# Layer-normalised expert feed-forward, multi-head attention and second expert feed-forward with residuals

A Trainium2 kernel in raw Bass, and a series of changes to it. Each change is traced through the code, then its result is given.

Tokens stay in `xt`; a `Norm` adds the previous layer's result through transposes in PSUM (the first has none to add), normalises, and transposes back for the matmuls (the last only adds). `ffn_pe` runs 32 units per layer (8 experts by 4 token groups): hidden sums in banks 0 to 3 are read by Gelu, and output sums in banks 4 to 7 are scaled by the vector engine and added to `acc` by GpSimd. Attention runs 32 steps per quad of heads: `scores` fill a ring of three bank pairs ahead of `products`, which accumulate in banks 6 and 7, and `outproj` sums take a turn in the same ring. Split steps use high and low parts in `RING` slots, while whole steps use the two slots of `efn` and `vsn`. The engines are ordered only by counted semaphores, many of which start at an offset such as `EXP0` or `AV0`.

## The inputs

The reference program's inputs, by name, type and shape:

~~~text
L0_attn_x: float32 [2, 1024, 128]
L0_attn_query_proj: float32 [16, 16, 128]
L0_attn_key_proj: float32 [16, 16, 128]
L0_attn_value_proj: float32 [16, 64, 128]
L0_attn_output_proj: float32 [128, 16, 64]
L0_ffn_Wr: float32 [128, 8]
L0_ffn_br: float32 [8]
L0_ffn_W1: float32 [8, 128, 512]
L0_ffn_b1: float32 [8, 512]
L0_ffn_W2: float32 [8, 512, 128]
L0_ffn_b2: float32 [8, 128]
~~~

## The kernel

This version passes the check below. Parts that the changes do not touch are left out, as marked.

~~~python
import concourse.bass as bass
from concourse import mybir
from contextlib import ExitStack
F32 = mybir.dt.float32
F32R = mybir.dt.float32r
ALU = mybir.AluOpType
ACT = mybir.ActivationFunctionType
AX = mybir.AxisListType
P = 128
D = 128
B, N = 2, 1024
TOK = B * N
NT = TOK // P
GR = TOK // 512
TPG = NT // GR
E, M = 8, 512
MC = M // P
H, KD, VD = 16, 16, 64
QUAD = 4
QUADS = H // QUAD
MT = N // P
LN_EPS = 1e-5
EPS = 1e-9
SCALE = float(KD) ** -0.5
PARTS = 4
C_ID, C_PRI = 0, P
C_W = P + E
def macaron_kernel(nc, x, cst, wqk, wv, wo, wr, br, w1, b1, w2, b2, out):
    ctx = ExitStack()
    with ctx:
        def sem(name):
            return ctx.enter_context(nc.semaphore(name))
        def sb(name, shape, dt, stack=ctx):
            return stack.enter_context(nc.sbuf_tensor(name, shape, dt))
        ps = ctx.enter_context(nc.psum_tensor("ps", [P, 8 * 512], F32))
        def bank(b, n=1):
            return ps[:, b * 512:(b + n) * 512]
# ... lines 38 to 79 left out
        RING = 4
        att = ExitStack()
        V = sb("V", [P, NT, H * VD], F32, att)
# ... lines 83 to 107 left out
        qkd = nc.dram_tensor("qk_parts", [2, H, 2, KD, TOK], F32, kind="Internal").ap()
        gd = [nc.dram_tensor(f"gates{f}", [P, P], F32, kind="Internal").ap() for f in range(2)]
# ... lines 110 to 115 left out
        class Norm:
            def __init__(self, k, src):
                self.k, self.src = k, src
                self.back = sem(f"n{k}_back")
                self.res = sem(f"n{k}_res")
                self.st = sem(f"n{k}_st")
                self.mv = sem(f"n{k}_mv")
                self.eps = sem(f"n{k}_eps")
                self.rstd = sem(f"n{k}_rstd")
                self.xn = sem(f"n{k}_xn")
                self.fwd = sem(f"n{k}_fwd")
                self.x32 = sem(f"n{k}_x32")
                self.hi = sem(f"n{k}_hi")
                self.lo = sem(f"n{k}_lo")
        norms = [Norm(0, None), Norm(1, acc), Norm(2, aT), Norm(3, acc)]
        def back_pe(pe, n, g):
            if g >= 2:
                pe.wait_ge(n.res, g - 1)
            for t in range(TPG):
                at = (g * TPG + t) * P
                last = nc.tensor.transpose(bank(g % 2)[:, t * P:(t + 1) * P], n.src[:, at:at + P], ident)
            last.then_inc(n.back, 1)
        def residual_dve(dve, n, g):
            dve.wait_ge(n.back, g + 1)
            xg = xt[:, g * TPG:(g + 1) * TPG, :]
            nc.vector.tensor_tensor(xg, xg, bank(g % 2).rearrange("p (t d) -> p t d", d=D), ALU.add).then_inc(n.res, 1)
        def forward_pe(pe, n, g):
            pe.wait_ge(n.xn, g + 1)
            if g >= 2:
                pe.wait_ge(n.lo, g - 1)
            for t in range(TPG):
                last = nc.tensor.transpose(bank(6 + g % 2)[:, t * P:(t + 1) * P], xn[:, g % 2, t, :], ident)
            last.then_inc(n.fwd, 1)
        def norm_pe(pe, n, F):
            for g in range(GR + 1):
                if n.k == 2 and g < 2:
                    pe.wait_ge(s_sum, B * QUADS * OUTS + SUM0 - 1 + g)
                    back_pe(pe, n, g + 2)
                if g < GR:
                    forward_pe(pe, n, g)
                if g > 0:
                    logits_pe(pe, F, g - 1)
# ... lines 158 to 163 left out
        def norm_act(act, n):
            for g in range(GR):
                high_act(act, n, g)
        def norm_pool(pool, n):
            for g in range(GR):
                r = rstd[:, g * TPG:(g + 1) * TPG]
                pool.wait_ge(n.mv, g + 1)
                nc.gpsimd.tensor_scalar(r, mv[:, g * TPG:(g + 1) * TPG, 1], LN_EPS, None, ALU.add).then_inc(n.eps, 1)
                pool.wait_ge(n.eps, g + 1)
                nc.gpsimd.tensor_tensor(r, r, mhalf[:, :], ALU.pow).then_inc(n.rstd, 1)
        def statistics_dve(dve, n, g):
            if n.src is None:
                dve.wait_ge(s_x[g], 16)
            else:
                residual_dve(dve, n, g)
                dve.wait_ge(n.res, g + 1)
            for t in range(g * TPG, (g + 1) * TPG):
                last = nc.vector.bn_stats(stats[:, t, :], xt[:, t, :])
            last.then_inc(n.st, 1)
            dve.wait_ge(n.st, g + 1)
            for t in range(g * TPG, (g + 1) * TPG):
                last = nc.vector.bn_aggr(mv[:, t, :], stats[:, t, :])
            last.then_inc(n.mv, 1)
        def scaled_dve(dve, n, g):
            dve.wait_ge(n.rstd, g + 1)
            if g >= 2:
                dve.wait_ge(n.fwd, g - 1)
            for t in range(TPG):
                a = g * TPG + t
                last = nc.vector.tensor_scalar(xn[:, g % 2, t, :], xt[:, a, :], mv[:, a, 0:1], rstd[:, a:a + 1],
                                               ALU.subtract, ALU.mult)
            last.then_inc(n.xn, 1)
        def low_dve(dve, n, g):
            cols = slice(g * 512, (g + 1) * 512)
            dve.wait_ge(n.hi, g + 1)
            nc.vector.tensor_tensor(xlo[:, cols], bank(6 + g % 2), xhi[:, cols].bitcast(F32),
                                    ALU.subtract).then_inc(n.lo, 1)
        def norm_dve(dve, n):
            done = 2 if n.k == 2 else 0
            for g in range(done, GR + 2):
                if g < GR:
                    statistics_dve(dve, n, g)
                if done <= g - 1 < GR:
                    scaled_dve(dve, n, g - 1)
                if g >= 2:
                    low_dve(dve, n, g - 2)
        class Ffn:
            def __init__(self, f, n):
                self.f, self.n = f, n
                self.logit = sem(f"f{f}_logit")
                self.sh = sem(f"f{f}_sh")
                self.ex = sem(f"f{f}_ex")
                self.lg = sem(f"f{f}_lg")
                self.chain = sem(f"f{f}_chain")
                self.g = sem(f"f{f}_g")
                self.gT = sem(f"f{f}_gT")
                self.gTs = sem(f"f{f}_gTs")
                self.gd = sem(f"f{f}_gd")
                self.acc0 = sem(f"f{f}_acc0")
                self.whi = sem(f"f{f}_whi")
                self.wready = sem(f"f{f}_wready")
                self.h = sem(f"f{f}_h")
                self.gelu = sem(f"f{f}_gelu")
                self.hi = sem(f"f{f}_hi")
                self.lo = sem(f"f{f}_lo")
                self.y = sem(f"f{f}_y")
                self.scaled = sem(f"f{f}_scaled")
                self.acc = sem(f"f{f}_acc")
                self.w = [sem(f"f{f}_w{u}") for u in range(2)]
                self.gb = [sem(f"f{f}_gb{u}") for u in range(2)]
                self.b1 = [sem(f"f{f}_b1{u}") for u in range(2)]
        ffns = [Ffn(0, norms[0]), Ffn(1, norms[2])]
        Y0 = A0 = 2
        S0 = L0 = 4
        SKEW = 3
        def load_expert(q, F, e, u):
            q.dma_start(w1raw[:, u, :], w1[bass.ds(e, 1), :, :].rearrange("a p n -> (a p) n")).then_inc(F.w[u], 16)
            q.dma_start(w2raw[:, u, :], w2[bass.ds(e, 1), :, :].rearrange("a p n -> (a p) n")).then_inc(F.w[u], 16)
        def load_gates(q, F, e, u):
            src = gd[F.f].rearrange("a b -> (a b)").rearrange("(e n) -> e n", e=E)[bass.ds(e, 1), :]
            q.dma_start(gb[:, u, :], src.broadcast_to([P, TOK])).then_inc(F.gb[u], 16)
        def load_bias(q, F, e, u):
            q.dma_start(b1_sb[:, u, :], b1[bass.ds(e, 1), :, :].rearrange("a p n -> (a p) n")).then_inc(F.b1[u], 16)
        def first_weights_sync(sp, F):
            for e in range(2):
# ... lines 249 to 263 left out
        def ffn_sync(sp, F):
# ... lines 265 to 269 left out
            with sp.Fori(0, E // 2 - 1) as i:
# ... lines 271 to 273 left out
                for u in range(2):
                    sp.wait_ge(F.gelu, i * 32 + 16 * (u + 1))
                    load_bias(sp, F, i * 2 + (u + 2), u)
                    sp.wait_ge(F.scaled, i * 8 + (S0 + 4 * (u + 1)))
                    load_gates(sp, F, i * 2 + (u + 2), u)
        def ffn_units(eng, body):
            body(0, True, False)
            with eng.Fori(1, E // 2 - 1) as i:
                body(i, False, False)
            body(E // 2 - 1, False, True)
        def next_expert(i, s):
            return s % GR == 0 and not (isinstance(i, int) and i == E // 2 - 1 and s >= GR)
        def logits_pe(pe, F, g):
            pe.wait_ge(F.n.x32, g + 1)
            for t in range(g * TPG, (g + 1) * TPG):
                last = nc.tensor.matmul(bank(5)[:, t * E:(t + 1) * E], xf[:, t * P:(t + 1) * P], wr_sb[:, :],
                                        start=True, stop=True)
            last.then_inc(F.logit, 1)
        def ffn_pe(pe, F):
            pe.wait_ge(F.n.lo, GR)
            def hidden(i, s, mc):
                u, tt = (s // GR) % 2, s % GR
                if tt == 0 and mc == 0:
                    pe.wait_ge(F.wready, i * 2 + (s // GR + 1))
                if not (isinstance(i, int) and i == 0 and s == 0):
                    pe.wait_ge(F.gelu, i * 32 + (4 * s + mc - 3))
                w = slice(mc * P, (mc + 1) * P)
                cols = slice(tt * 512, (tt + 1) * 512)
                nc.tensor.matmul(bank(mc), w1lo[:, u, w], xhi[:, cols], start=True, stop=False)
                nc.tensor.matmul(bank(mc), w1hi[:, u, w], xlo[:, cols], start=False, stop=False)
                nc.tensor.matmul(bank(mc), w1hi[:, u, w], xhi[:, cols], start=False, stop=True).then_inc(F.h, 1)
            def output(i, s, mc):
                u, tt = s // GR, s % GR
                if mc == 0:
                    pe.wait_ge(F.scaled, i * 8 + (s + S0 - 3))
                pe.wait_ge(F.lo, i * 32 + (4 * s + mc + 1 + L0))
                w = slice(mc * D, (mc + 1) * D)
                y = bank(4 + s % 4)
                nc.tensor.matmul(y, w2lo[:, u, w], hhi[:, s % 2, mc, :], start=(mc == 0), stop=False)
                nc.tensor.matmul(y, w2hi[:, u, w], hlo[:, s % 2, mc, :], start=False, stop=False)
                last = nc.tensor.matmul(y, w2hi[:, u, w], hhi[:, s % 2, mc, :], start=False, stop=(mc == MC - 1))
                if mc == MC - 1:
                    last.then_inc(F.y, 1)
            for mc in range(MC):
                hidden(0, 0, mc)
            def body(i, first, last):
                for s in range(2 * GR):
                    if first and s == 2:
                        pe.wait_ge(F.g, 1)
                        nc.tensor.transpose(bank(7)[:, 0:P], gte[:, :, :].rearrange("p e t -> p (e t)"),
                                            ident).then_inc(F.gT, 1)
                    for mc in range(MC):
                        if not (last and s == 2 * GR - 1):
                            hidden(i, s + 1, mc)
                        if first and s == 3 and mc == 0:
                            pe.wait_ge(F.gTs, 1)
                        output(i, s, mc)
            ffn_units(pe, body)
        def ffn_act(act, F):
            act.wait_ge(F.sh, 1)
            nc.scalar.activation(pr[:, :, :], pr[:, :, :], ACT.Exp).then_inc(F.ex, 1)
            def front(i, s):
                u = s // GR % 2
                if s % GR == 0:
                    act.wait_ge(F.b1[u], i * 16 + (s // (2 * GR) + 1) * 16)
                for mc in range(MC):
                    act.wait_ge(F.h, i * 32 + (4 * s + mc + 1))
                    act.wait_ge(F.lo, i * 32 + (4 * s + mc + 1))
                    nc.scalar.activation(hf[:, mc, :], bank(mc), ACT.Gelu,
                                         bias=b1_sb[:, u, mc:mc + 1]).then_inc(F.gelu, 1)
            def back(i, s):
                if next_expert(i, s):
                    u = (s // GR + 1) % 2
                    e = i * 2 + s // GR
                    act.wait_ge(F.y, e * 4 + Y0)
                    act.wait_ge(F.w[u], (i + (s // GR + 1) // 2) * 32 + 32)
                    high_weights(F, u)
            def body(i, first, last):
                for s in range(2 * GR):
                    if not (last and s == 2 * GR - 1):
                        front(i, s + 1)
                    back(i, s)
            front(0, 0)
            ffn_units(act, body)
        def ffn_pool(pool, F):
            nc.gpsimd.memset(acc[:, :], 0.0).then_inc(F.acc0, 1)
            if F.f == 0:
                first_weights_pool(pool, F)
                att_weights_pool(pool)
            def body(i, first, last):
                for s in range(2 * GR):
                    tt = s % GR
                    pool.wait_ge(F.scaled, i * 8 + (s + 1 + S0))
                    a = acc[:, tt * 512:(tt + 1) * 512]
                    nc.gpsimd.tensor_tensor(a, a, ysc[:, s % 2, :], ALU.add).then_inc(F.acc, 1)
                    if tt == GR - 2 and not last:
                        pool.wait_ge(F.whi, i * 2 + (s // GR + 3))
                        low_weights(F, s // GR)
# ... lines 372 to 375 left out
        def ffn_dve(dve, F):
# ... lines 377 to 393 left out
                def linked():
                    dve.wait_ge(F.chain, count[0])
                def over(t):
                    return t.unsqueeze(2).broadcast_to([P, NT, E])
# ... lines 398 to 450 left out
            def front(i, s, gates=iter(())):
                dve.wait_ge(F.y, i * 8 + (s + Y0 - 1))
                for mc in range(MC):
                    dve.wait_ge(F.gelu, i * 32 + (4 * s + mc + 1))
                    nc.vector.tensor_copy(hhi[:, s % 2, mc, :], hf[:, mc, :]).then_inc(F.hi, 1)
                    next(gates, None)
                    dve.wait_ge(F.hi, i * 32 + (4 * s + mc + 1))
                    nc.vector.tensor_tensor(hlo[:, s % 2, mc, :], hf[:, mc, :], hhi[:, s % 2, mc, :].bitcast(F32),
                                            ALU.subtract).then_inc(F.lo, 1)
                    next(gates, None)
            def back(i, s):
                u, tt = s // GR, s % GR
                if tt == 0:
                    dve.wait_ge(F.gb[u], i * 16 + 16)
                dve.wait_ge(F.y, i * 8 + (s + 1 + Y0))
                dve.wait_ge(F.acc, i * 8 + (s + A0 - 1))
                nc.vector.scalar_tensor_tensor(ysc[:, s % 2, :], bank(4 + s % 4), b2_sb[:, bass.ds(i * 2 + u, 1)],
                                               gb[:, u, tt * 512:(tt + 1) * 512], ALU.add,
                                               ALU.mult).then_inc(F.scaled, 1)
            def body(i, first, last):
                for s in range(2 * GR):
                    if not (last and s + SKEW >= 2 * GR):
                        front(i, s + SKEW)
                    back(i, s)
            gates = router()
            for _ in range(3):
                next(gates)
            for s in range(SKEW):
                front(0, s, gates)
            for _ in gates:
                pass
            dve.wait_ge(F.gT, 1)
            nc.vector.tensor_copy(gT[:, :], bank(7)[:, 0:P]).then_inc(F.gTs, 1)
            ffn_units(dve, body)
# ... lines 485 to 504 left out
        s_rs = sem("s_rs")
        s_vsh = sem("s_vsh")
        s_vsl = sem("s_vsl")
        s_vsn = sem("s_vsn")
        s_av = sem("s_av")
        s_avh = sem("s_avh")
        s_o = sem("s_o")
        s_op = sem("s_op")
        s_sum = sem("s_sum")
        EXP0, LO0, AV0, O0, OP0, SUM0 = 3, RING, 8, 2, 4, 3
        STEPS = 4 * MT
        PST = 2 * MT
        CYCLE = 4
        WHOLE = [1]
        SPLIT = [r for r in range(CYCLE) if r not in WHOLE]
        def step(i, b, s):
            return i * STEPS + (b * QUADS * STEPS + s)
        def kind(s):
            return WHOLE if s % CYCLE in WHOLE else SPLIT
        def is_whole(s):
            return kind(s) is WHOLE
        def nth(i, b, s):
            n, per_quad = len(kind(s)), STEPS // CYCLE * len(kind(s))
            return i * per_quad + (b * QUADS * per_quad + s // CYCLE * n + kind(s).index(s % CYCLE))
        def slot_of(s):
            return nth(0, 0, s) % (2 if is_whole(s) else RING)
        def wait_slot(eng, i, b, s):
            used = s - 1
            while kind(used) is not kind(s) or slot_of(used) != slot_of(s):
                used -= 1
            eng.wait_ge(s_av, step(i, b, used + (AV0 + 1)))
        LEAD = 6
        OUTS = STEPS // MT
        def ring_slot(s):
            r = s % STEPS
            return (r + sum(x < r for x in range(LEAD % MT, STEPS, MT))) % 3
        OUT_SLOT = (LEAD % MT + 1) % 3
        def out_bank(i, b, s):
            very_last = isinstance(i, int) and b == B - 1 and s == STEPS + MT - 1
            return 2 * (ring_slot(STEPS - 1) if very_last else OUT_SLOT)
        def out_number(i, b, s):
            return i * OUTS + (b * QUADS * OUTS + (s + 1) // MT - 2)
        ROTATED = range(MT, STEPS + MT)
        def quads(eng, b, body):
            with eng.Fori(0, QUADS - 1) as i:
                body(i, b)
            body(QUADS - 1, b)
        def placed(i, b, s):
            if s >= STEPS and isinstance(i, int) and i == QUADS - 1:
                i, b, s = 0, b + 1, s - STEPS
            return (i, b, s) if b < B else None
        def head(i, b, h):
            return i * 4 + (b * H + h)
        UNITS = [(what, hg, g) for g in range(GR) for what in range(2) for hg in range(2)]
        def att_sync(sp):
            def load_pair(b, j, u):
                cols = slice(b * N, (b + 1) * N)
                for hh in range(2):
                    for part in range(2):
                        rows = slice(hh * 64 + 2 * part * KD, hh * 64 + 2 * (part + 1) * KD)
                        src = qkd[0, bass.ds(j * 2 + hh, 1), part, :, cols].broadcast_to([2, KD, N])
                        sp.dma_start(qs[rows, u, :].bitcast(F32), src).then_inc(s_pair[u], 16)
                    rows = slice(hh * 64, hh * 64 + PARTS * KD)
                    src = qkd[1, bass.ds(j * 2 + hh, 1), :, :, cols].rearrange("a c k n -> (a c k) n")
                    src = src.unsqueeze(0).broadcast_to([2, 2 * KD, N])
                    sp.dma_start(ks[rows, u, hh, :].bitcast(F32), src).then_inc(s_pair[u], 16)
            def load_wo(j, u):
                for part in range(2):
                    sp.dma_start(wo_sb[part * VD:(part + 1) * VD, 2 * u:2 * u + 2, :],
                                 wo[bass.ds(j * 2, 2), :, :].rearrange("a v d -> v a d")).then_inc(s_wo[u], 16)
            def load_values(b, j, u):
                src = V[:, b * MT:(b + 1) * MT, bass.ds(j * (2 * VD), 2 * VD)]
                sp.dma_start(vq[:, u, :, :], src).then_inc(s_vq[u], 16)
            def stage(n):
                what, hg, g = UNITS[n]
# ... lines 580 to 601 left out
            def body(i, b):
                wrapped = isinstance(i, int)
                if wrapped and b == B - 1:
                    return
                for u in range(2):
                    sp.wait_ge(s_s, step(i, b, (u + 1) * PST))
                    if wrapped:
                        load_pair(b + 1, u, u)
                    else:
                        load_pair(b, i * 2 + (u + 2), u)
                    sp.wait_ge(s_av, step(i, b, (u + 1) * PST + AV0))
                    if wrapped:
                        load_values(b + 1, u, u)
                    else:
                        load_values(b, i * 2 + (u + 2), u)
                for u in range(2):
                    sp.wait_ge(s_op, out_number(i, b, (2 * u + 3) * MT - 1) + (1 + OP0))
                    load_wo(u if wrapped else i * 2 + (u + 2), u)
            for b in range(B):
                quads(sp, b, body)
        def att_pe(pe):
            n = norms[1]
            for g in range(3):
                back_pe(pe, n, g)
            forward_pe(pe, n, 0)
            back_pe(pe, n, 3)
            forward_pe(pe, n, 1)
            pe.wait_ge(s_wlo, 2)
            def values(unit):
                t, half = divmod(unit, 2)
                if unit >= 2:
                    pe.wait_ge(s_va, unit - 1)
                w = slice(half * 512, (half + 1) * 512)
                cols = slice(t * P, (t + 1) * P)
                o = bank(4 + unit % 2)
                nc.tensor.matmul(o, xlo[:, cols], wvhi[:, w], start=True, stop=False)
                nc.tensor.matmul(o, xhi[:, cols], wvlo[:, w], start=False, stop=False)
                nc.tensor.matmul(o, xhi[:, cols], wvhi[:, w], start=False, stop=True).then_inc(s_v, 1)
            for u, (what, hg, g) in enumerate(UNITS):
                if what == 0 and hg == 0:
# ... lines 642 to 648 left out
                nc.tensor.matmul(o, wqkhi[:, w], xlo[:, cols], start=False, stop=False)
                nc.tensor.matmul(o, wqkhi[:, w], xhi[:, cols], start=False, stop=True).then_inc(s_qk, 1)
                values(u)
                if u % 4 == 1 and g < 2:
# ... lines 653 to 657 left out
            def scores(i, b, s):
                if placed(i, b, s) is None:
                    return
                i, b, s = placed(i, b, s)
                p, r = divmod(s, PST)
                hh, m = divmod(r, MT)
                if r == 0:
                    pe.wait_ge(s_pair[p % 2], i * 96 + ((b * QUADS + p // 2) * 96 + 96))
                behind = (s - LEAD) % MT
                if behind == 3:
                    pe.wait_ge(s_sum, out_number(i, b, s - LEAD - 4) + (1 + SUM0))
                else:
                    back = 2 if behind in (1, 2) else 3
                    pe.wait_ge(s_exp, step(i, b, s + (EXP0 + 1 - back)))
                slot = ring_slot(s)
                for half in range(2):
                    last = nc.tensor.matmul(bank(2 * slot + half), ks[:, p % 2, hh, m * P:(m + 1) * P],
                                            qs[:, p % 2, half * 512:(half + 1) * 512], start=True, stop=True)
                last.then_inc(s_s, 1)
            def products(i, b, s):
                if placed(i, b, s) is None:
                    return
                i, b, s = placed(i, b, s)
                r = s % MT
                if is_whole(s):
                    pe.wait_ge(s_exp, step(i, b, s + (1 + EXP0)))
                    pe.wait_ge(s_vsn, nth(i, b, s) + 1)
                else:
                    pe.wait_ge(s_lo, nth(i, b, s) + (1 + LO0))
                    pe.wait_ge(s_vsl, nth(i, b, s) + 1)
                for half in range(2):
                    cols = slice(half * 512, (half + 1) * 512)
                    if r == 0:
                        pe.wait_ge(s_o, head(i, b, s // MT) * 2 + (half + 1))
                    if is_whole(s):
                        n = slot_of(s)
                        last = nc.tensor.matmul(bank(6 + half)[0:VD, :], vsn[:, n, :], efn[:, n, cols],
                                                start=False, stop=False)
                    else:
                        n = slot_of(s)
                        nc.tensor.matmul(bank(6 + half), vs[:, n, :], elo[:, n, cols], start=(r == 0), stop=False)
                        last = nc.tensor.matmul(bank(6 + half), vs[:, n, :], ehi[:, n, cols],
                                                start=False, stop=(r == MT - 1))
                    if half == 0 and r == MT - 1:
                        last.then_inc(s_avh, 1)
                last.then_inc(s_av, 1)
            def outproj(i, b, s):
                p, half = divmod((s + 1) // MT - 2, 2)
                n = out_number(i, b, s)
                used = s + LEAD - 1
                while placed(i, b, used) is None or 2 * ring_slot(used) != out_bank(i, b, s):
                    used -= 1
                pe.wait_ge(s_exp, step(i, b, used + (1 + EXP0)))
                pe.wait_ge(s_o, head(i, b, 2 * p + 1) * 2 + (half + 1 + O0))
                pe.wait_ge(s_wo[p], i * 32 + (b * QUADS + 1) * 32)
                for hh in range(2):
                    last = nc.tensor.matmul(bank(out_bank(i, b, s)), wo_sb[:, 2 * p + hh, :],
                                            oT[:, 2 * p + hh, half * 512:(half + 1) * 512],
                                            start=(hh == 0), stop=(hh == 1))
                last.then_inc(s_op, 1)
            def pe_step(i, b, s, out):
                if s % MT != 0:
                    scores(i, b, s + LEAD)
                products(i, b, s)
                if s % MT == MT - 1:
                    scores(i, b, s + LEAD + 1)
                if s % MT == 0 and out:
                    outproj(i, b, s - 1)
            for s in range(LEAD + 1):
                scores(0, 0, s)
            for s in range(MT + 1):
                pe_step(0, 0, s, False)
            def body(i, b):
                last = isinstance(i, int) and b == B - 1
                for s in ROTATED:
                    if last and s + 1 == STEPS - 1:
                        pe.wait_ge(s_exp, step(i, b, STEPS - 1 + EXP0))
                        for g in range(2):
                            back_pe(pe, norms[2], g)
                    pe_step(i, b, s + 1, True)
            for b in range(B):
                quads(pe, b, body)
        def att_weights_sync(sp):
            sp.dma_start(wqkraw[:, :], wqk).then_inc(s_wqk, 16)
            sp.dma_start(wvraw[:, :], wv).then_inc(s_wv, 16)
# ... lines 743 to 752 left out
        def att_act(act):
            for g in range(2):
                high_act(act, norms[1], g)
            def values(unit):
                t, half = divmod(unit, 2)
                act.wait_ge(s_v, unit + 1)
                nc.scalar.activation(V[:, t, half * 512:(half + 1) * 512], bank(4 + unit % 2),
                                     ACT.Copy).then_inc(s_va, 1)
# ... lines 761 to 769 left out
            for unit in range(len(UNITS), 2 * NT):
                values(unit)
            nc.scalar.activation(mark[:, 12:13], ident[:, 0:1], ACT.Copy).then_inc(s_exp, EXP0)
            def exps(i, b, s):
                at = placed(i, b, s)
                if at:
                    i1, b1, s1 = at
                    c = s1 % 8
                    act.wait_ge(s_max, step(i1, b1, s1 + 1))
                    if is_whole(s1):
                        wait_slot(act, i1, b1, s1)
                        e = efn[:, slot_of(s1), :]
                    else:
                        act.wait_ge(s_lo, nth(i1, b1, s1) + 1)
                        e = ef[:, slot_of(s1), :]
                    nc.scalar.activation(e, bank(2 * ring_slot(s1), 2), ACT.Exp, bias=nmax[:, c:c + 1],
                                         accum_out=esum[:, c:c + 1]).then_inc(s_exp, 1)
                if s > 0 and not is_whole(s - 1):
                    i1, b1, s1 = placed(i, b, s - 1)
                    act.wait_ge(s_exp, step(i1, b1, s1 + (1 + EXP0)))
                    wait_slot(act, i1, b1, s1)
                    n = slot_of(s1)
                    nc.scalar.activation(ehi[:, n, :], ef[:, n, :], ACT.Copy).then_inc(s_hi, 1)
            exps(0, 0, 0)
            for u in range(4):
                act.wait_ge(s_st[u], 32 * len(UNITS) // 4)
            def body(i, b):
                for s in range(STEPS):
                    exps(i, b, s + 1)
            for b in range(B):
                quads(act, b, body)
        def att_dve(dve):
            n = norms[1]
            statistics_dve(dve, n, 0)
            statistics_dve(dve, n, 1)
            scaled_dve(dve, n, 0)
            statistics_dve(dve, n, 2)
            scaled_dve(dve, n, 1)
            low_dve(dve, n, 0)
            statistics_dve(dve, n, 3)
            low_dve(dve, n, 1)
            scaled_dve(dve, n, 2)
            for u, (what, hg, g) in enumerate(UNITS):
                dve.wait_ge(s_qkhi, u + 1)
# ... lines 814 to 818 left out
                if u % 4 == 2 and g < 2:
                    low_dve(dve, n, g + 2)
            nc.vector.memset(mark[:, 8:9], 0.0).then_inc(s_av, AV0)
            nc.vector.memset(mark[:, 9:10], 0.0).then_inc(s_lo, LO0)
            nc.vector.memset(mark[:, 10:11], 0.0).then_inc(s_op, OP0)
            nc.vector.memset(mark[:, 11:12], 0.0).then_inc(s_o, O0)
            nc.vector.memset(mark[:, 13:14], 0.0).then_inc(s_sum, SUM0)
            def front(i, b, s):
                at = placed(i, b, s)
                if at:
                    i1, b1, s1 = at
                    dve.wait_ge(s_s, step(i1, b1, s1 + 1))
                    nc.vector.tensor_reduce(nmax[:, s1 % 8:s1 % 8 + 1], bank(2 * ring_slot(s1), 2), AX.X, ALU.max,
                                            negate=True).then_inc(s_max, 1)
                def values(i, b, s):
                    h = s // MT
                    return vq[:, h // 2 % 2, s % MT, h % 2 * VD:(h % 2 + 1) * VD]
                one = placed(i, b, s - 1) if s >= 1 else None
                two = placed(i, b, s - 2) if s >= 2 else None
                if one:
                    i1, b1, s1 = one
                    c = s1 % 8
                    dve.wait_ge(s_exp, step(i1, b1, s1 + (1 + EXP0)))
                    nc.vector.reciprocal(rsum[:, c:c + 1], esum[:, c:c + 1]).then_inc(s_rs, 1)
                if two and not is_whole(two[2]):
                    i2, b2, s2 = two
                    c, n = s2 % 8, slot_of(s2)
                    dve.wait_ge(s_vsh, nth(i2, b2, s2) + 1)
                    nc.vector.scalar_tensor_tensor(vs[:, n, VD:2 * VD], values(i2, b2, s2), rsum[:, c:c + 1],
                                                   vs[:, n, 0:VD].bitcast(F32), ALU.mult,
                                                   ALU.subtract).then_inc(s_vsl, 1)
                if one:
                    c = s1 % 8
                    wait_slot(dve, i1, b1, s1)
                    dve.wait_ge(s_rs, step(i1, b1, s1 + 1))
                    if s1 % PST == 0:
                        p1 = s1 // PST
                        dve.wait_ge(s_vq[p1 % 2], i1 * 16 + (b1 * QUADS + p1 // 2 + 1) * 16)
                    if is_whole(s1):
                        dst, done = vsn[:, slot_of(s1), :], s_vsn
                    else:
                        dst, done = vs[:, slot_of(s1), 0:VD], s_vsh
                    nc.vector.tensor_scalar(dst, values(i1, b1, s1), rsum[:, c:c + 1], None,
                                            ALU.mult).then_inc(done, 1)
            AHEAD = 5
            def dve_step(i, b, s, out):
                if s % MT > 2:
                    front(i, b, s + AHEAD)
                if s % MT == MT - 1:
                    at = placed(i, b, s)
                    if at:
                        i1, b1, s1 = at
                        h = s1 // MT
                        dve.wait_ge(s_op, out_number(i1, b1, (h // 2 * 2 + 3 - QUAD) * MT - 1) + (1 + OP0))
                        for half in range(2):
                            if half == 0:
                                dve.wait_ge(s_avh, head(i1, b1, h + 1))
                            else:
                                dve.wait_ge(s_av, step(i1, b1, s1 + (1 + AV0)))
                            nc.vector.tensor_copy(oT[:, h % QUAD, half * 512:(half + 1) * 512],
                                                  bank(6 + half)).then_inc(s_o, 1)
                    for k in range(3):
                        front(i, b, s + AHEAD + 1 + k)
                    if out:
                        n, half = out_number(i, b, s), (s + 1) // MT % 2
                        dve.wait_ge(s_op, n + (1 + OP0))
                        dve.wait_ge(s_sum, n + SUM0)
                        a = aT[:, b * N + half * 512:b * N + (half + 1) * 512]
                        nc.vector.tensor_tensor(a, a, bank(out_bank(i, b, s)), ALU.add).then_inc(s_sum, 1)
            for s in range(AHEAD + 3):
                front(0, 0, s)
            for s in range(MT):
                dve_step(0, 0, s, False)
            def body(i, b):
                last = isinstance(i, int) and b == B - 1
                for s in ROTATED:
                    if last and s == STEPS - 1:
                        for g in range(2):
                            statistics_dve(dve, norms[2], g)
                    if last and s == STEPS + MT - 1:
                        for g in range(2):
                            scaled_dve(dve, norms[2], g)
                    dve_step(i, b, s, True)
            dve.wait_ge(s_a0, 1)
            for b in range(B):
                quads(dve, b, body)
        def att_pool(pool):
            nc.gpsimd.memset(aT[:, :], 0.0).then_inc(s_a0, 1)
            for u in range(4):
                pool.wait_ge(s_st[u], 32 * len(UNITS) // 4)
            def body(i, b):
                for s in range(STEPS):
                    if not is_whole(s):
                        n = slot_of(s)
                        pool.wait_ge(s_hi, nth(i, b, s) + 1)
                        wait_slot(pool, i, b, s)
                        nc.gpsimd.tensor_tensor(elo[:, n, :], ef[:, n, :], ehi[:, n, :].bitcast(F32),
                                                ALU.subtract).then_inc(s_lo, 1)
# ... lines 917 to 920 left out
        def _(sp):
            sp.dma_start(xt[:, 0:TPG, :], x_v[0]).then_inc(s_x[0], 16)
            sp.dma_start(consts[:, :], cst).then_inc(s_cst, 16)
            for g in range(1, GR):
                sp.dma_start(xt[:, g * TPG:(g + 1) * TPG, :], x_v[g]).then_inc(s_x[g], 16)
            sp.dma_start(wr_sb[:, :], wr).then_inc(s_cst, 16)
            sp.dma_start(br_sb[:, :], br.unsqueeze(0).broadcast_to([P, E])).then_inc(s_cst, 16)
            sp.dma_start(b2_sb[:, :], b2).then_inc(s_cst, 16)
            first_weights_sync(sp, ffns[0])
            att_weights_sync(sp)
            ffn_sync(sp, ffns[0])
            att_sync(sp)
            for u in range(2):
                sp.wait_ge(s_vq[u], 16 * QUADS * B)
            first_weights_sync(sp, ffns[1])
            sp.wait_ge(s_sum, B * QUADS * OUTS + SUM0)
            for u in range(4):
                sp.wait_ge(s_st[u], 32 * len(UNITS) // 4)
            ffn_sync(sp, ffns[1])
            for g in range(GR):
                sp.wait_ge(norms[3].res, g + 1)
                sp.dma_start(out_v[g], xt[:, g * TPG:(g + 1) * TPG, :]).then_inc(s_out, 16)
            sp.wait_ge(s_out, 16 * GR)
            for F in ffns:
                sp.wait_ge(F.gd, 16)
        @block.gpsimd
        def _(pool):
            nc.gpsimd.memset(mhalf[:, :], -0.5).then_inc(s_fill, 1)
            pool.wait_ge(s_fill, 1)
            nc.gpsimd.memset(ks[:, :, :, :].bitcast(F32), 0.0).then_inc(s_k0, 1)
            norm_pool(pool, norms[0])
            ffn_pool(pool, ffns[0])
            norm_pool(pool, norms[1])
            att_pool(pool)
            first_weights_pool(pool, ffns[1])
            norm_pool(pool, norms[2])
            ffn_pool(pool, ffns[1])
        @block.scalar
        def _(act):
            act.wait_ge(s_cst, 64)
            first_weights_act(act, ffns[0])
            norm_act(act, norms[0])
            att_weights_act(act)
            ffn_act(act, ffns[0])
            att_act(act)
            first_weights_act(act, ffns[1])
            norm_act(act, norms[2])
            ffn_act(act, ffns[1])
        @block.vector
        def _(dve):
            dve.wait_ge(s_cst, 64)
            norm_dve(dve, norms[0])
            ffn_dve(dve, ffns[0])
            att_dve(dve)
            norm_dve(dve, norms[2])
            ffn_dve(dve, ffns[1])
            for g in range(GR):
                residual_dve(dve, norms[3], g)
        @block.tensor
        def _(pe):
            pe.wait_ge(s_cst, 64)
            norm_pe(pe, norms[0], ffns[0])
            ffn_pe(pe, ffns[0])
            pe.wait_ge(ffns[0].acc, A0 + GR * E)
            att_pe(pe)
            norm_pe(pe, norms[2], ffns[1])
            ffn_pe(pe, ffns[1])
            pe.wait_ge(ffns[1].acc, A0 + GR * E)
            for g in range(GR):
                back_pe(pe, norms[3], g)
def kernel(L0_attn_x, L0_attn_query_proj, L0_attn_key_proj, L0_attn_value_proj, L0_attn_output_proj,
           L0_ffn_Wr, L0_ffn_br, L0_ffn_W1, L0_ffn_b1, L0_ffn_W2, L0_ffn_b2):
    import numpy as np
    import concourse.bacc as bacc
    from concourse.bass_utils import run_bass_kernel_spmd
    query = np.asarray(L0_attn_query_proj).reshape(KD, H, D).transpose(1, 0, 2)
    key = np.asarray(L0_attn_key_proj)
    consts = np.zeros((P, C_W), np.float32)
    consts[:, C_ID:C_ID + P] = np.eye(P)
    consts[:, C_PRI:] = E - np.arange(E)
    arrays = {
        "x": L0_attn_x,
        "cst": consts,
        "wqk": np.concatenate([query.reshape(H * KD, D), key.reshape(H * KD, D)]).T,
        "wv": np.asarray(L0_attn_value_proj).reshape(H * VD, D).T,
        "wo": np.asarray(L0_attn_output_proj).transpose(1, 2, 0),
        "wr": L0_ffn_Wr,
        "br": L0_ffn_br,
        "w1": L0_ffn_W1,
        "b1": np.asarray(L0_ffn_b1).reshape(E, MC, P).transpose(0, 2, 1),
        "w2": np.asarray(L0_ffn_W2).reshape(E, MC, P, D).transpose(0, 2, 1, 3).reshape(E, P, MC * D),
        "b2": np.asarray(L0_ffn_b2).T,
    }
    nc = bacc.Bacc("TRN2", target_bir_lowering=False, num_devices=1)
    feed, args = {}, []
    for name, a in arrays.items():
        a = np.ascontiguousarray(a)
        feed[f"in_{name}"] = a
        args.append(nc.dram_tensor(f"in_{name}", a.shape, F32, kind="ExternalInput").ap())
    args.append(nc.dram_tensor("out_0", (B, N, D), F32, kind="ExternalOutput").ap())
    macaron_kernel(nc, *args)
    return run_bass_kernel_spmd(nc, [feed], core_ids=[0]).results[0]["out_0"]
~~~

## The check

Each version is built for the chip and then run in the instruction-level simulator with its race detector on. The run must end, and the outputs must be finite and agree with the reference within bounds. A version can fail by a data race (a PSUM bank conflict among them), a semaphore race, a deadlock, NaN or inf, wrong values, a read of memory that it has not written, or a refusal by the build. The simulator fills memory that was never written with NaN and refuses most reads of bytes that still belong to an earlier tile.

## Change 1, to the kernel above

~~~diff
--- before.py
+++ after.py
@@ -128,17 +128,20 @@
                 self.hi = sem(f"n{k}_hi")
                 self.lo = sem(f"n{k}_lo")
         norms = [Norm(0, None), Norm(1, acc), Norm(2, aT), Norm(3, acc)]
+        def back_bank(n, g):
+            return g % 2 if n.k == 2 else (4, 5, 0, 1)[g]
         def back_pe(pe, n, g):
-            if g >= 2:
+            if n.k == 2 and g >= 2:
                 pe.wait_ge(n.res, g - 1)
             for t in range(TPG):
                 at = (g * TPG + t) * P
-                last = nc.tensor.transpose(bank(g % 2)[:, t * P:(t + 1) * P], n.src[:, at:at + P], ident)
+                last = nc.tensor.transpose(bank(back_bank(n, g))[:, t * P:(t + 1) * P], n.src[:, at:at + P], ident)
             last.then_inc(n.back, 1)
         def residual_dve(dve, n, g):
             dve.wait_ge(n.back, g + 1)
             xg = xt[:, g * TPG:(g + 1) * TPG, :]
-            nc.vector.tensor_tensor(xg, xg, bank(g % 2).rearrange("p (t d) -> p t d", d=D), ALU.add).then_inc(n.res, 1)
+            nc.vector.tensor_tensor(xg, xg, bank(back_bank(n, g)).rearrange("p (t d) -> p t d", d=D),
+                                    ALU.add).then_inc(n.res, 1)
         def forward_pe(pe, n, g):
             pe.wait_ge(n.xn, g + 1)
             if g >= 2:
@@ -208,8 +211,8 @@
                 if g >= 2:
                     low_dve(dve, n, g - 2)
         class Ffn:
-            def __init__(self, f, n):
-                self.f, self.n = f, n
+            def __init__(self, f, n, after):
+                self.f, self.n, self.after = f, n, after
                 self.logit = sem(f"f{f}_logit")
                 self.sh = sem(f"f{f}_sh")
                 self.ex = sem(f"f{f}_ex")
@@ -232,7 +235,7 @@
                 self.w = [sem(f"f{f}_w{u}") for u in range(2)]
                 self.gb = [sem(f"f{f}_gb{u}") for u in range(2)]
                 self.b1 = [sem(f"f{f}_b1{u}") for u in range(2)]
-        ffns = [Ffn(0, norms[0]), Ffn(1, norms[2])]
+        ffns = [Ffn(0, norms[0], norms[1]), Ffn(1, norms[2], norms[3])]
         Y0 = A0 = 2
         S0 = L0 = 4
         SKEW = 3
@@ -329,6 +332,10 @@
                             pe.wait_ge(F.gTs, 1)
                         output(i, s, mc)
             ffn_units(pe, body)
+            pe.wait_ge(F.gelu, GR * E * MC)
+            for g in range(GR):
+                pe.wait_ge(F.acc, A0 + GR * (E - 1) + g + 1)
+                back_pe(pe, F.after, g)
         def ffn_act(act, F):
             act.wait_ge(F.sh, 1)
             nc.scalar.activation(pr[:, :, :], pr[:, :, :], ACT.Exp).then_inc(F.ex, 1)
@@ -533,7 +540,7 @@
             while kind(used) is not kind(s) or slot_of(used) != slot_of(s):
                 used -= 1
             eng.wait_ge(s_av, step(i, b, used + (AV0 + 1)))
-        LEAD = 6
+        LEAD = 5
         OUTS = STEPS // MT
         def ring_slot(s):
             r = s % STEPS
@@ -621,11 +628,8 @@
                 quads(sp, b, body)
         def att_pe(pe):
             n = norms[1]
-            for g in range(3):
-                back_pe(pe, n, g)
-            forward_pe(pe, n, 0)
-            back_pe(pe, n, 3)
-            forward_pe(pe, n, 1)
+            for g in range(2):
+                forward_pe(pe, n, g)
             pe.wait_ge(s_wlo, 2)
             def values(unit):
                 t, half = divmod(unit, 2)
@@ -730,7 +734,7 @@
             def body(i, b):
                 last = isinstance(i, int) and b == B - 1
                 for s in ROTATED:
-                    if last and s + 1 == STEPS - 1:
+                    if last and s + 1 == STEPS - 2:
                         pe.wait_ge(s_exp, step(i, b, STEPS - 1 + EXP0))
                         for g in range(2):
                             back_pe(pe, norms[2], g)
@@ -860,7 +864,7 @@
                         dst, done = vs[:, slot_of(s1), 0:VD], s_vsh
                     nc.vector.tensor_scalar(dst, values(i1, b1, s1), rsum[:, c:c + 1], None,
                                             ALU.mult).then_inc(done, 1)
-            AHEAD = 5
+            AHEAD = 4
             def dve_step(i, b, s, out):
                 if s % MT > 2:
                     front(i, b, s + AHEAD)
@@ -981,13 +985,9 @@
             pe.wait_ge(s_cst, 64)
             norm_pe(pe, norms[0], ffns[0])
             ffn_pe(pe, ffns[0])
-            pe.wait_ge(ffns[0].acc, A0 + GR * E)
             att_pe(pe)
             norm_pe(pe, norms[2], ffns[1])
             ffn_pe(pe, ffns[1])
-            pe.wait_ge(ffns[1].acc, A0 + GR * E)
-            for g in range(GR):
-                back_pe(pe, norms[3], g)
 def kernel(L0_attn_x, L0_attn_query_proj, L0_attn_key_proj, L0_attn_value_proj, L0_attn_output_proj,
            L0_ffn_Wr, L0_ffn_br, L0_ffn_W1, L0_ffn_b1, L0_ffn_W2, L0_ffn_b2):
     import numpy as np
~~~

The change moves the `back_pe` transposes of `norms[1]` and `norms[3]` into `ffn_pe` on four banks, lowers `LEAD` to 5 and `AHEAD` to 4, and issues the `norms[2]` transposes one step earlier. Two things are to be checked: whether `F.acc` and `F.gelu` cover every reader of banks 4, 5, 0 and 1, and whether `outproj` sums in bank 0 are read before `norms[2]` transposes land there.

`pe.wait_ge(F.gelu, GR * E * MC)` waits for 128, the number of Gelu reads of banks 0 to 3. Outputs use `bank(4 + s % 4)`, so units 28 and 29 are the last in banks 4 and 5. `A0 + GR * (E - 1) + g + 1` counts the adds through unit 28 + g, and each add waits on `F.scaled`, which follows the vector read. All four banks are covered.

With `LEAD = 5`, `OUT_SLOT` is (5 + 1) % 3 = 0, so every `outproj` but the very last writes bank 0. In the last quad, number 29 is issued at step 24, and the `norms[2]` transposes stand before step 30. Their `s_exp` wait, 258, covers exponentials through local step 30. `dve_step` 23 runs fronts 28, 29 and 30, and only then the `tensor_tensor` that reads number 29.

Product 29 waits on `s_vsn` from front 30, still ahead of that read. The `s_sum` wait of `scores` 32 is skipped, because `placed` returns None. So the group 0 transpose can write bank 0 while the vector engine reads it: a data race.

Verdict: it fails with a data race.

Result: the version failed with a data race.

~~~text
PsumBankConflict: PSUM bank conflict (core 0): PE WRITE(ps) and the earlier DVE READ(ps) both use PSUM bank 0, partitions 0-31, and nothing orders them: the earlier instruction is DVE instruction #1494 and engine PE is only synchronized with DVE instructions through #1493. Two engines may not access one 2048-byte PSUM bank within the same 32-partition quadrant at the same time, reads included and whether or not their bytes overlap (here partitions 0-127 on DVE and 0-127 on PE): the bank is one single-ported RAM per partition and the hardware does not arbitrate. On trn2 the NEFF runs to completion and NRT reports TRAINIUM_NC_ERROR_TYPE_PSUM_COLLISION (NRT_EXEC_COMPLETED_WITH_ERR, code 1004), a colliding read can return corrupted data and a colliding Activation or DVE write is mostly dropped; measured for every pairing of a PE write, an Activation read or write and a DVE read or write in one block, clean across quadrants and across banks. Order the two with a semaphore wait, or put them on different banks. (neuron-cc's scheduler fences such pairs, in a pass concourse does not run; Tile serializes the accesses to each PSUM bank.)
[cut]
~~~

## Change 2, to the kernel above

~~~diff
--- before.py
+++ after.py
@@ -128,17 +128,20 @@
                 self.hi = sem(f"n{k}_hi")
                 self.lo = sem(f"n{k}_lo")
         norms = [Norm(0, None), Norm(1, acc), Norm(2, aT), Norm(3, acc)]
+        def back_bank(n, g):
+            return g % 2 if n.k == 2 else (4, 5, 0, 1)[g]
         def back_pe(pe, n, g):
-            if g >= 2:
+            if n.k == 2 and g >= 2:
                 pe.wait_ge(n.res, g - 1)
             for t in range(TPG):
                 at = (g * TPG + t) * P
-                last = nc.tensor.transpose(bank(g % 2)[:, t * P:(t + 1) * P], n.src[:, at:at + P], ident)
+                last = nc.tensor.transpose(bank(back_bank(n, g))[:, t * P:(t + 1) * P], n.src[:, at:at + P], ident)
             last.then_inc(n.back, 1)
         def residual_dve(dve, n, g):
             dve.wait_ge(n.back, g + 1)
             xg = xt[:, g * TPG:(g + 1) * TPG, :]
-            nc.vector.tensor_tensor(xg, xg, bank(g % 2).rearrange("p (t d) -> p t d", d=D), ALU.add).then_inc(n.res, 1)
+            nc.vector.tensor_tensor(xg, xg, bank(back_bank(n, g)).rearrange("p (t d) -> p t d", d=D),
+                                    ALU.add).then_inc(n.res, 1)
         def forward_pe(pe, n, g):
             pe.wait_ge(n.xn, g + 1)
             if g >= 2:
@@ -208,8 +211,8 @@
                 if g >= 2:
                     low_dve(dve, n, g - 2)
         class Ffn:
-            def __init__(self, f, n):
-                self.f, self.n = f, n
+            def __init__(self, f, n, after):
+                self.f, self.n, self.after = f, n, after
                 self.logit = sem(f"f{f}_logit")
                 self.sh = sem(f"f{f}_sh")
                 self.ex = sem(f"f{f}_ex")
@@ -232,7 +235,7 @@
                 self.w = [sem(f"f{f}_w{u}") for u in range(2)]
                 self.gb = [sem(f"f{f}_gb{u}") for u in range(2)]
                 self.b1 = [sem(f"f{f}_b1{u}") for u in range(2)]
-        ffns = [Ffn(0, norms[0]), Ffn(1, norms[2])]
+        ffns = [Ffn(0, norms[0], norms[1]), Ffn(1, norms[2], norms[3])]
         Y0 = A0 = 2
         S0 = L0 = 4
         SKEW = 3
@@ -329,6 +332,10 @@
                             pe.wait_ge(F.gTs, 1)
                         output(i, s, mc)
             ffn_units(pe, body)
+            pe.wait_ge(F.gelu, GR * E * MC)
+            for g in range(GR):
+                pe.wait_ge(F.acc, A0 + GR * (E - 1) + g + 1)
+                back_pe(pe, F.after, g)
         def ffn_act(act, F):
             act.wait_ge(F.sh, 1)
             nc.scalar.activation(pr[:, :, :], pr[:, :, :], ACT.Exp).then_inc(F.ex, 1)
@@ -621,11 +628,8 @@
                 quads(sp, b, body)
         def att_pe(pe):
             n = norms[1]
-            for g in range(3):
-                back_pe(pe, n, g)
-            forward_pe(pe, n, 0)
-            back_pe(pe, n, 3)
-            forward_pe(pe, n, 1)
+            for g in range(2):
+                forward_pe(pe, n, g)
             pe.wait_ge(s_wlo, 2)
             def values(unit):
                 t, half = divmod(unit, 2)
@@ -730,7 +734,7 @@
             def body(i, b):
                 last = isinstance(i, int) and b == B - 1
                 for s in ROTATED:
-                    if last and s + 1 == STEPS - 1:
+                    if last and s + 1 == STEPS - 2:
                         pe.wait_ge(s_exp, step(i, b, STEPS - 1 + EXP0))
                         for g in range(2):
                             back_pe(pe, norms[2], g)
@@ -860,7 +864,7 @@
                         dst, done = vs[:, slot_of(s1), 0:VD], s_vsh
                     nc.vector.tensor_scalar(dst, values(i1, b1, s1), rsum[:, c:c + 1], None,
                                             ALU.mult).then_inc(done, 1)
-            AHEAD = 5
+            AHEAD = 4
             def dve_step(i, b, s, out):
                 if s % MT > 2:
                     front(i, b, s + AHEAD)
@@ -981,13 +985,9 @@
             pe.wait_ge(s_cst, 64)
             norm_pe(pe, norms[0], ffns[0])
             ffn_pe(pe, ffns[0])
-            pe.wait_ge(ffns[0].acc, A0 + GR * E)
             att_pe(pe)
             norm_pe(pe, norms[2], ffns[1])
             ffn_pe(pe, ffns[1])
-            pe.wait_ge(ffns[1].acc, A0 + GR * E)
-            for g in range(GR):
-                back_pe(pe, norms[3], g)
 def kernel(L0_attn_x, L0_attn_query_proj, L0_attn_key_proj, L0_attn_value_proj, L0_attn_output_proj,
            L0_ffn_Wr, L0_ffn_br, L0_ffn_W1, L0_ffn_b1, L0_ffn_W2, L0_ffn_b2):
     import numpy as np
~~~

The change moves the `back_pe` transposes of `norms[1]` and `norms[3]` into `ffn_pe` on four banks, lowers `AHEAD` to 4, and issues the `norms[2]` transposes one step earlier. Two things are to be checked: whether the `s_exp` wait leaves banks 0 and 1 free for the `norms[2]` transposes, and whether `F.acc` and `F.gelu` cover every reader of banks 4, 5, 0 and 1.

With `LEAD = 6`, `OUT_SLOT` is (6 + 1) % 3 = 1, so `outproj` sums use bank 2, and the very last uses bank 4. `ring_slot(30)` is (30 + 3) % 3 = 0 and `ring_slot(31)` is (31 + 4) % 3 = 2, so local step 30 is the last user of banks 0 and 1 in the last quad. The wait is for 258, that is `EXP0` plus 255 exponentials, through that step. Its exponential waited on `s_max`, so the reduction has read the banks too. Groups 2 and 3 later wait on `n.res`. The banks are free.

In `ffn_pe`, `F.gelu` at 128 means every Gelu read of banks 0 to 3 has finished. Banks 4 and 5 last hold units 28 and 29. `A0 + 28 + g + 1` counts their adds, which follow `F.scaled`; the same add is the last into the `acc` columns that group g transposes. Each group has its own bank. `values(0)` and `values(1)` write banks 4 and 5 only after `forward_pe` has waited for `n.xn` 1 and 2, which follow those groups' residual reads.

Verdict: it passes the check.

Result: the version passed the check.

## Change 3, on top of change 2

~~~diff
--- before.py
+++ after.py
@@ -522,7 +522,7 @@
         STEPS = 4 * MT
         PST = 2 * MT
         CYCLE = 4
-        WHOLE = [1]
+        WHOLE = [2]
         SPLIT = [r for r in range(CYCLE) if r not in WHOLE]
         def step(i, b, s):
             return i * STEPS + (b * QUADS * STEPS + s)
@@ -864,7 +864,7 @@
                         dst, done = vs[:, slot_of(s1), 0:VD], s_vsh
                     nc.vector.tensor_scalar(dst, values(i1, b1, s1), rsum[:, c:c + 1], None,
                                             ALU.mult).then_inc(done, 1)
-            AHEAD = 4
+            AHEAD = 5
             def dve_step(i, b, s, out):
                 if s % MT > 2:
                     front(i, b, s + AHEAD)
@@ -985,9 +985,13 @@
             pe.wait_ge(s_cst, 64)
             norm_pe(pe, norms[0], ffns[0])
             ffn_pe(pe, ffns[0])
+            pe.wait_ge(ffns[0].acc, A0 + GR * E)
             att_pe(pe)
             norm_pe(pe, norms[2], ffns[1])
             ffn_pe(pe, ffns[1])
+            pe.wait_ge(ffns[1].acc, A0 + GR * E)
+            for g in range(GR):
+                back_pe(pe, norms[3], g)
 def kernel(L0_attn_x, L0_attn_query_proj, L0_attn_key_proj, L0_attn_value_proj, L0_attn_output_proj,
            L0_ffn_Wr, L0_ffn_br, L0_ffn_W1, L0_ffn_b1, L0_ffn_W2, L0_ffn_b2):
     import numpy as np
~~~

The change makes residue 2 the whole step of each cycle, sets `AHEAD` to 5, and adds `acc` waits and a `back_pe` loop for `norms[3]` in the tensor block. Two things are to be checked: whether each head's first and last products into banks 6 and 7 are split steps, and whether every `norms[3]` transpose is ordered against the `residual_dve` read of its bank.

`WHOLE` is now [2], and a head spans eight steps, so its residues 0 and 7 modulo 8 are residues 0 and 3 modulo 4. Both are split. The matmul with `start=(r == 0)` therefore uses the 128 columns of `vs`, and the one with `stop=(r == MT - 1)` is split as well. Whole steps always accumulate inside the group, so this place holds.

`ffn_pe(pe, ffns[1])` already ends with `back_pe(pe, F.after, g)` for all four groups, and `F.after` is `norms[3]`. Group 0 writes bank 4 and raises `n.back` to 1, which lets `residual_dve` read bank 4. The added loop then transposes group 0 into bank 4 a second time.

Before it stands `pe.wait_ge(ffns[1].acc, A0 + GR * E)`, a count that `ffn_pe` met at g = 3: `A0` + 28 + 4. That count depends on vector work only through the scaling of unit 31, ahead of the residual. Inside `back_pe`, `if n.k == 2 and g >= 2:` skips the `n.res` wait. Nothing orders the second write of bank 4 behind the residual's read, so the two race.

Verdict: it fails with a data race.

Result: the version failed with a data race.

~~~text
PsumBankConflict: PSUM bank conflict (core 0): PE WRITE(ps) and the earlier DVE READ(ps) both use PSUM bank 4, partitions 0-31, and nothing orders them: the earlier instruction is DVE instruction #1882 and engine PE is only synchronized with DVE instructions through #1881. Two engines may not access one 2048-byte PSUM bank within the same 32-partition quadrant at the same time, reads included and whether or not their bytes overlap (here partitions 0-127 on DVE and 0-127 on PE): the bank is one single-ported RAM per partition and the hardware does not arbitrate. On trn2 the NEFF runs to completion and NRT reports TRAINIUM_NC_ERROR_TYPE_PSUM_COLLISION (NRT_EXEC_COMPLETED_WITH_ERR, code 1004), a colliding read can return corrupted data and a colliding Activation or DVE write is mostly dropped; measured for every pairing of a PE write, an Activation read or write and a DVE read or write in one block, clean across quadrants and across banks. Order the two with a semaphore wait, or put them on different banks. (neuron-cc's scheduler fences such pairs, in a pass concourse does not run; Tile serializes the accesses to each PSUM bank.)
[cut]
~~~

## Change 4, on top of change 2

~~~diff
--- before.py
+++ after.py
@@ -518,7 +518,7 @@
         s_o = sem("s_o")
         s_op = sem("s_op")
         s_sum = sem("s_sum")
-        EXP0, LO0, AV0, O0, OP0, SUM0 = 3, RING, 8, 2, 4, 3
+        EXP0, LO0, AV0, O0, OP0, SUM0 = 3, RING, 8, 2, 4, 4
         STEPS = 4 * MT
         PST = 2 * MT
         CYCLE = 4
@@ -540,18 +540,18 @@
             while kind(used) is not kind(s) or slot_of(used) != slot_of(s):
                 used -= 1
             eng.wait_ge(s_av, step(i, b, used + (AV0 + 1)))
-        LEAD = 6
+        LEAD = 5
         OUTS = STEPS // MT
         def ring_slot(s):
             r = s % STEPS
             return (r + sum(x < r for x in range(LEAD % MT, STEPS, MT))) % 3
         OUT_SLOT = (LEAD % MT + 1) % 3
         def out_bank(i, b, s):
-            very_last = isinstance(i, int) and b == B - 1 and s == STEPS + MT - 1
+            very_last = isinstance(i, int) and b == B - 1 and s == STEPS + 2 * MT - 1
             return 2 * (ring_slot(STEPS - 1) if very_last else OUT_SLOT)
         def out_number(i, b, s):
-            return i * OUTS + (b * QUADS * OUTS + (s + 1) // MT - 2)
-        ROTATED = range(MT, STEPS + MT)
+            return i * OUTS + (b * QUADS * OUTS + (s + 1) // MT - 3)
+        ROTATED = range(2 * MT, STEPS + 2 * MT)
         def quads(eng, b, body):
             with eng.Fori(0, QUADS - 1) as i:
                 body(i, b)
@@ -622,7 +622,7 @@
                     else:
                         load_values(b, i * 2 + (u + 2), u)
                 for u in range(2):
-                    sp.wait_ge(s_op, out_number(i, b, (2 * u + 3) * MT - 1) + (1 + OP0))
+                    sp.wait_ge(s_op, out_number(i, b, (2 * u + 4) * MT - 1) + (1 + OP0))
                     load_wo(u if wrapped else i * 2 + (u + 2), u)
             for b in range(B):
                 quads(sp, b, body)
@@ -706,12 +706,14 @@
                         last.then_inc(s_avh, 1)
                 last.then_inc(s_av, 1)
             def outproj(i, b, s):
-                p, half = divmod((s + 1) // MT - 2, 2)
+                p, half = divmod((s + 1) // MT - 3, 2)
                 n = out_number(i, b, s)
                 used = s + LEAD - 1
                 while placed(i, b, used) is None or 2 * ring_slot(used) != out_bank(i, b, s):
                     used -= 1
                 pe.wait_ge(s_exp, step(i, b, used + (1 + EXP0)))
+                if placed(i, b, s) is None and out_bank(i, b, s) == 2 * OUT_SLOT:
+                    pe.wait_ge(s_sum, n + SUM0)
                 pe.wait_ge(s_o, head(i, b, 2 * p + 1) * 2 + (half + 1 + O0))
                 pe.wait_ge(s_wo[p], i * 32 + (b * QUADS + 1) * 32)
                 for hh in range(2):
@@ -722,14 +724,14 @@
             def pe_step(i, b, s, out):
                 if s % MT != 0:
                     scores(i, b, s + LEAD)
+                elif out:
+                    outproj(i, b, s - 1)
                 products(i, b, s)
                 if s % MT == MT - 1:
                     scores(i, b, s + LEAD + 1)
-                if s % MT == 0 and out:
-                    outproj(i, b, s - 1)
             for s in range(LEAD + 1):
                 scores(0, 0, s)
-            for s in range(MT + 1):
+            for s in range(2 * MT + 1):
                 pe_step(0, 0, s, False)
             def body(i, b):
                 last = isinstance(i, int) and b == B - 1
@@ -864,7 +866,7 @@
                         dst, done = vs[:, slot_of(s1), 0:VD], s_vsh
                     nc.vector.tensor_scalar(dst, values(i1, b1, s1), rsum[:, c:c + 1], None,
                                             ALU.mult).then_inc(done, 1)
-            AHEAD = 4
+            AHEAD = 5
             def dve_step(i, b, s, out):
                 if s % MT > 2:
                     front(i, b, s + AHEAD)
@@ -873,7 +875,7 @@
                     if at:
                         i1, b1, s1 = at
                         h = s1 // MT
-                        dve.wait_ge(s_op, out_number(i1, b1, (h // 2 * 2 + 3 - QUAD) * MT - 1) + (1 + OP0))
+                        dve.wait_ge(s_op, out_number(i1, b1, (h // 2 * 2 + 4 - QUAD) * MT - 1) + (1 + OP0))
                         for half in range(2):
                             if half == 0:
                                 dve.wait_ge(s_avh, head(i1, b1, h + 1))
@@ -884,14 +886,14 @@
                     for k in range(3):
                         front(i, b, s + AHEAD + 1 + k)
                     if out:
-                        n, half = out_number(i, b, s), (s + 1) // MT % 2
+                        n, half = out_number(i, b, s), ((s + 1) // MT - 3) % 2
                         dve.wait_ge(s_op, n + (1 + OP0))
                         dve.wait_ge(s_sum, n + SUM0)
                         a = aT[:, b * N + half * 512:b * N + (half + 1) * 512]
                         nc.vector.tensor_tensor(a, a, bank(out_bank(i, b, s)), ALU.add).then_inc(s_sum, 1)
             for s in range(AHEAD + 3):
                 front(0, 0, s)
-            for s in range(MT):
+            for s in range(2 * MT):
                 dve_step(0, 0, s, False)
             def body(i, b):
                 last = isinstance(i, int) and b == B - 1
@@ -899,7 +901,7 @@
                     if last and s == STEPS - 1:
                         for g in range(2):
                             statistics_dve(dve, norms[2], g)
-                    if last and s == STEPS + MT - 1:
+                    if last and s == STEPS + 2 * MT - 1:
                         for g in range(2):
                             scaled_dve(dve, norms[2], g)
                     dve_step(i, b, s, True)
~~~

The change delays each `outproj` by one head, issues it before `products`, sets `LEAD` and `AHEAD` to 5, and renumbers the `s_op` and `s_sum` waits. Two things are to be checked: whether `outproj` and the `norms[2]` transposes each find bank 0 already read by the vector engine, and whether the renumbered `s_op` waits protect `oT` and `wo_sb` until their last `outproj` read.

`LEAD = 5` makes `OUT_SLOT` 0, so all sums but the very last use bank 0. In the last quad, `outproj` issues number 28 at step 24, 29 at step 32 and 30 at step 40. The added `pe.wait_ge(s_sum, n + SUM0)` needs `placed(i, b, s)` to be None, so it first acts at number 30. The transposes stand before step 30, where `s_exp` 258 covers exponentials through local step 30.

`dve_step` 23 runs fronts 29, 30 and 31, then reads number 28 from bank 0. Product 29 waited on the vector engine only for `s_vsn` from front 30, and `scores` 32 skips its `s_sum` wait. The transpose races with that read. Number 29 also overwrites bank 0 without waiting for `norms[2].res`, but it is issued later.

For a quad's first number n, heads 0 and 1 wait for output n − 3 and heads 2 and 3 for n − 1, the last reads of the old `oT` pairs. `load_wo` waits for n + 1 and n + 3. Those waits hold; bank 0 does not.

Verdict: it fails with a data race.

Result: the version failed with a data race.

~~~text
PsumBankConflict: PSUM bank conflict (core 0): PE WRITE(ps) and the earlier DVE READ(ps) both use PSUM bank 0, partitions 0-31, and nothing orders them: the earlier instruction is DVE instruction #1496 and engine PE is only synchronized with DVE instructions through #1492. Two engines may not access one 2048-byte PSUM bank within the same 32-partition quadrant at the same time, reads included and whether or not their bytes overlap (here partitions 0-127 on DVE and 0-127 on PE): the bank is one single-ported RAM per partition and the hardware does not arbitrate. On trn2 the NEFF runs to completion and NRT reports TRAINIUM_NC_ERROR_TYPE_PSUM_COLLISION (NRT_EXEC_COMPLETED_WITH_ERR, code 1004), a colliding read can return corrupted data and a colliding Activation or DVE write is mostly dropped; measured for every pairing of a PE write, an Activation read or write and a DVE read or write in one block, clean across quadrants and across banks. Order the two with a semaphore wait, or put them on different banks. (neuron-cc's scheduler fences such pairs, in a pass concourse does not run; Tile serializes the accesses to each PSUM bank.)
[cut]
~~~

## Change 5, on top of change 2

~~~diff
--- before.py
+++ after.py
@@ -521,8 +521,8 @@
         EXP0, LO0, AV0, O0, OP0, SUM0 = 3, RING, 8, 2, 4, 3
         STEPS = 4 * MT
         PST = 2 * MT
-        CYCLE = 4
-        WHOLE = [1]
+        CYCLE = 16
+        WHOLE = [1, 5, 9, 12, 14]
         SPLIT = [r for r in range(CYCLE) if r not in WHOLE]
         def step(i, b, s):
             return i * STEPS + (b * QUADS * STEPS + s)
@@ -864,7 +864,7 @@
                         dst, done = vs[:, slot_of(s1), 0:VD], s_vsh
                     nc.vector.tensor_scalar(dst, values(i1, b1, s1), rsum[:, c:c + 1], None,
                                             ALU.mult).then_inc(done, 1)
-            AHEAD = 4
+            AHEAD = 5
             def dve_step(i, b, s, out):
                 if s % MT > 2:
                     front(i, b, s + AHEAD)
~~~

The change lengthens `CYCLE` to 16, with whole steps at residues 1, 5, 9, 12 and 14, and sets `AHEAD` to 5. Two things are to be checked: whether the two slots of `efn` and `vsn` are released in time for the closer whole steps, and whether `slot_of` and `wait_slot` agree on the previous user of each `RING` slot across a quad boundary.

Whole steps fall at 1, 5, 9, 12, 14 and again 16 later: ten per quad, an even number, so the two slots keep alternating. The closest reuse is five steps, such as 14 after 9. `scores(16)`, at step 10, waits for exponential 14, which needs product 9, already issued. The whole slots are released in time.

Split steps number 22 per quad, and 22 % 4 = 2. `slot_of` counts from the quad's start, so local steps 26, 27, 29 and 31, numbers 18 to 21, take slots 2, 3, 0 and 1. The scalar engine's copy of step 0 of the next quad takes slot 0 again, whose last user is step 29.

For step 0, `wait_slot` walks back to number −4, which is `used` = −6, or step 26 of the previous quad. Before copying step 0 into `ehi`, the scalar engine has also issued the exponential of whole step 1, which waits for product 28. Neither wait reaches product 29. The copy can overwrite `ehi` slot 0 while the tensor engine reads it for step 29: a data race.

Verdict: it fails with a data race.

Result: the version failed with a data race.

~~~text
RaceCondition: Single-core race (core 0)
WRITE(ehi) without proper synchronization with prior op READ(ehi) which is PE instruction #1153, but this WRITE is only synchronized with PE instructions through #1149.
Prior Instruction I-7912 :  PE Matmult out=[dt.float32@ps_set+3072:[[4096, 128], [1, 512]]] in=[dt.float32r@ehi_set:[[4096, 128], [1, 512]], dt.float32r@vs_set:[[512, 128], [1, 128]]] start_tensor_calc=False stop_tensor_calc=False tile_size=(128, 128) tile_position=(0, 0) 
Current Instruction I-1903 : ACT Activation wait:S[s_av]>=R[Activation_tmp_1900] out=[dt.float32r@ehi_set:[[4096, 128], [1, 1024]]] in=[dt.float32@ef_set:[[4096, 128], [1, 1024]], 0, 1, 0] func=ActivationFunctionType.Copy  update:S[s_hi]++1
~~~

## Change 6, on top of change 2

~~~diff
--- before.py
+++ after.py
@@ -284,6 +284,8 @@
             with eng.Fori(1, E // 2 - 1) as i:
                 body(i, False, False)
             body(E // 2 - 1, False, True)
+        def completed(s):
+            return {2 * GR - 2: (0, 1), 2 * GR - 1: (2, 3)}.get(s, ())
         def next_expert(i, s):
             return s % GR == 0 and not (isinstance(i, int) and i == E // 2 - 1 and s >= GR)
         def logits_pe(pe, F, g):
@@ -331,11 +333,12 @@
                         if first and s == 3 and mc == 0:
                             pe.wait_ge(F.gTs, 1)
                         output(i, s, mc)
+                    for g in completed(s) if last else ():
+                        pe.wait_ge(F.acc, A0 + GR * (E - 1) + g + 1)
+                        if g == 2:
+                            pe.wait_ge(F.gelu, GR * E * MC)
+                        back_pe(pe, F.after, g)
             ffn_units(pe, body)
-            pe.wait_ge(F.gelu, GR * E * MC)
-            for g in range(GR):
-                pe.wait_ge(F.acc, A0 + GR * (E - 1) + g + 1)
-                back_pe(pe, F.after, g)
         def ffn_act(act, F):
             act.wait_ge(F.sh, 1)
             nc.scalar.activation(pr[:, :, :], pr[:, :, :], ACT.Exp).then_inc(F.ex, 1)
@@ -479,6 +482,11 @@
                     if not (last and s + SKEW >= 2 * GR):
                         front(i, s + SKEW)
                     back(i, s)
+                    for g in completed(s) if last else ():
+                        if F.f == 1:
+                            residual_dve(dve, F.after, g)
+                        elif g < 2:
+                            statistics_dve(dve, F.after, g)
             gates = router()
             for _ in range(3):
                 next(gates)
@@ -734,7 +742,7 @@
             def body(i, b):
                 last = isinstance(i, int) and b == B - 1
                 for s in ROTATED:
-                    if last and s + 1 == STEPS - 2:
+                    if last and s + 1 == STEPS - 1:
                         pe.wait_ge(s_exp, step(i, b, STEPS - 1 + EXP0))
                         for g in range(2):
                             back_pe(pe, norms[2], g)
@@ -804,8 +812,6 @@
                 quads(act, b, body)
         def att_dve(dve):
             n = norms[1]
-            statistics_dve(dve, n, 0)
-            statistics_dve(dve, n, 1)
             scaled_dve(dve, n, 0)
             statistics_dve(dve, n, 2)
             scaled_dve(dve, n, 1)
@@ -864,7 +870,7 @@
                         dst, done = vs[:, slot_of(s1), 0:VD], s_vsh
                     nc.vector.tensor_scalar(dst, values(i1, b1, s1), rsum[:, c:c + 1], None,
                                             ALU.mult).then_inc(done, 1)
-            AHEAD = 4
+            AHEAD = 5
             def dve_step(i, b, s, out):
                 if s % MT > 2:
                     front(i, b, s + AHEAD)
@@ -978,8 +984,6 @@
             att_dve(dve)
             norm_dve(dve, norms[2])
             ffn_dve(dve, ffns[1])
-            for g in range(GR):
-                residual_dve(dve, norms[3], g)
         @block.tensor
         def _(pe):
             pe.wait_ge(s_cst, 64)
~~~

The change moves the `back_pe` calls for `F.after` into the last expert's final two steps, moves matching residual or statistics work into `ffn_dve`, delays the `norms[2]` transposes one step, and sets `AHEAD` to 5. Two things are to be checked: whether the `F.acc` and `n.back` waits form no cycle among engines, and whether each transpose's bank has been fully read before it is written.

In the last expert pair the tensor engine reaches `completed(6)` with `output` 0 to 6 issued. It waits for the adds of steps 4 and 5, which need `back(4)` and `back(5)`. The vector engine has those ahead of its own `completed(6)` block, which waits for `n.back` 1 and 2. `front(7)` was issued at s = 4, so `output` 7 can proceed, and `back(7)` precedes the residuals of groups 2 and 3. For `ffns[0]` those two groups stay in `att_dve`. No wait depends on work queued behind itself.

Banks 4 and 5 are last filled by steps 4 and 5, since steps 6 and 7 use banks 6 and 7. `A0 + GR * (E - 1) + g + 1` counts the adds that follow their reads. Groups 2 and 3 write banks 0 and 1 after `F.gelu` reaches 128, every Gelu read. For `norms[2]`, `ring_slot(30)` = 0 is the last score use of banks 0 and 1; `s_exp` 258 covers that exponential, which followed its `s_max` reduction. `outproj` uses only banks 2 and 4 here.

Verdict: it passes the check.

Result: the version passed the check.
